# Edge pass: the running maximum and the decay factors move into a PSUM bank, the turned source rows go down to one bank, and the tensor and scalar engines' unit schedules are re-staged

A Trainium2 kernel in raw Bass, reviewed for correctness before it was run.

## The reference

~~~python
import numpy as np
import jax
import jax.numpy as jnp
def _softmax(x, axis=-1):
    return jax.nn.softmax(x, axis=axis)
def _gelu(x):
    return jax.nn.gelu(x, approximate=True)
def _silu(x):
    return jax.nn.silu(x)
def _sigmoid(x):
    return jax.nn.sigmoid(x)
def _layernorm(x, axis=-1, eps=1e-05):
    m = jnp.mean(x, axis=axis, keepdims=True)
    v = jnp.var(x, axis=axis, keepdims=True)
    return (x - m) / jnp.sqrt(v + eps)
def _scatter_add(tgt, idx, src, axis=0):
    return tgt.at[idx].add(src)
def _segment_sum(src, seg, n):
    return jax.ops.segment_sum(src, seg, n)
kernel_name = 'mk_gnn_preln_d1_gnn_r8_719f78'
def setup_inputs(seed: int=0):
    np.random.seed(seed)
    _w = jnp.asarray
    def _rec_inputs():
        import jax
        import jax.numpy as jnp
        _gk = jax.random.key(seed)
        x = -0.000202 + 1 * jax.random.normal(jax.random.fold_in(_gk, 1), (12500, 128), jnp.float32)
        _s = jax.random.randint(jax.random.fold_in(_gk, 2), (100000,), 0, 12500, jnp.int32)
        _d = jax.random.randint(jax.random.fold_in(_gk, 3), (100000,), 0, 12500, jnp.int32)
        _loop = jnp.arange(12500, dtype=jnp.int32)
        src = jnp.concatenate([_s, _d, _loop])
        dst = jnp.concatenate([_d, _s, _loop])
        _o = jnp.argsort(dst, stable=True)
        src = src[_o]
        dst = dst[_o]
        edge_attr_128 = -8.513e-05 + 0.999844 * jax.random.normal(jax.random.fold_in(_gk, 12), (212500, 128), jnp.float32)
        edge_weight1 = jax.random.uniform(jax.random.fold_in(_gk, 13), (212500, 1), jnp.float32, 0.0, 0.999998)
        return (x, src, dst, edge_attr_128, edge_weight1)
    x, src, dst, edge_attr_128, edge_weight1 = _rec_inputs()
    def _L0_gnn_setup():
        import jax, jax.numpy as jnp
        import numpy as np
        import math
        NUM_HEADS = 8
        HEAD_DIM = 16
        SCALE = 1.0 / math.sqrt(HEAD_DIM)
        def _segment_softmax(logits, seg, num):
            m = jax.ops.segment_max(logits, seg, num_segments=num)
            m = jax.lax.stop_gradient(jnp.where(jnp.isfinite(m), m, 0.0))
            e = jnp.exp(logits - m[seg])
            den = jax.ops.segment_sum(e, seg, num_segments=num)
            den = jnp.where(den == 0, 1.0, den)
            return e / den[seg]
        key = jax.random.key(seed)
        ks = jax.random.split(key, 9)
        N, E, F = (6250, 80000, 128)
        node_h = jax.random.normal(ks[0], (N, F), jnp.float32)
        edge_h = jax.random.normal(ks[1], (E, F), jnp.float32)
        distance = jax.random.uniform(ks[2], (E, 1), jnp.float32, minval=0.1, maxval=1.0)
        src = jax.random.randint(ks[3], (E,), 0, N, jnp.int32)
        dst = jax.random.randint(ks[4], (E,), 0, N, jnp.int32)
        def lin(k):
            kw, kb = jax.random.split(k)
            W = jax.random.normal(kw, (F, F), jnp.float32) / math.sqrt(F)
            b = jax.random.normal(kb, (F,), jnp.float32) * 0.02
            return (W, b)
        Wq, bq = lin(ks[5])
        Wk, bk = lin(ks[6])
        Wv, bv = lin(ks[7])
        Wo, bo = lin(ks[8])
        lam = jnp.array(1.0, jnp.float32)
        return dict(node_h=node_h, edge_h=edge_h, distance=distance, Wq=Wq, bq=bq, Wk=Wk, bk=bk, Wv=Wv, bv=bv, Wo=Wo, bo=bo, lam=lam, src=src, dst=dst)
    _L0_gnn_all = _L0_gnn_setup()
    _L0_gnn_in = {k: v for k, v in _L0_gnn_all.items() if k in ('Wq', 'bq', 'Wk', 'bk', 'Wv', 'bv', 'Wo', 'bo', 'lam')}
    del _L0_gnn_all
    return {'x': x, 'src': src, 'dst': dst, 'edge_attr_128': edge_attr_128, 'edge_weight1': edge_weight1, 'L0_gnn_Wq': _L0_gnn_in['Wq'], 'L0_gnn_bq': _L0_gnn_in['bq'], 'L0_gnn_Wk': _L0_gnn_in['Wk'], 'L0_gnn_bk': _L0_gnn_in['bk'], 'L0_gnn_Wv': _L0_gnn_in['Wv'], 'L0_gnn_bv': _L0_gnn_in['bv'], 'L0_gnn_Wo': _L0_gnn_in['Wo'], 'L0_gnn_bo': _L0_gnn_in['bo'], 'L0_gnn_lam': _L0_gnn_in['lam']}
def reference(x, src, dst, edge_attr_128, edge_weight1, L0_gnn_Wq, L0_gnn_bq, L0_gnn_Wk, L0_gnn_bk, L0_gnn_Wv, L0_gnn_bv, L0_gnn_Wo, L0_gnn_bo, L0_gnn_lam):
    import jax
    import jax.numpy as jnp
    def _L0_gnn_ref(node_h, edge_h, distance, Wq, bq, Wk, bk, Wv, bv, Wo, bo, lam, src, dst):
        import jax, jax.numpy as jnp
        import numpy as np
        import math
        NUM_HEADS = 8
        HEAD_DIM = 16
        SCALE = 1.0 / math.sqrt(HEAD_DIM)
        def _segment_softmax(logits, seg, num):
            m = jax.ops.segment_max(logits, seg, num_segments=num)
            m = jax.lax.stop_gradient(jnp.where(jnp.isfinite(m), m, 0.0))
            e = jnp.exp(logits - m[seg])
            den = jax.ops.segment_sum(e, seg, num_segments=num)
            den = jnp.where(den == 0, 1.0, den)
            return e / den[seg]
        N = node_h.shape[0]
        q = (node_h @ Wq.T + bq).reshape(N, NUM_HEADS, HEAD_DIM)
        k = (edge_h @ Wk.T + bk).reshape(-1, NUM_HEADS, HEAD_DIM)
        v = (node_h @ Wv.T + bv).reshape(N, NUM_HEADS, HEAD_DIM)
        qs, qd = (q[src], q[dst])
        in_m = jnp.sum(qs * k, axis=-1)
        out_m = jnp.sum(qd * k, axis=-1)
        diag_m = jnp.sum(qs * qd, axis=-1)
        att = jnp.power(distance, lam)
        score = (_segment_softmax(in_m * SCALE, dst, N) + _segment_softmax(out_m * SCALE, dst, N) + _segment_softmax(diag_m * SCALE, dst, N)) * att
        h = jax.ops.segment_sum(score[..., None] * v[dst], dst, num_segments=N)
        h = h.reshape(N, NUM_HEADS * HEAD_DIM)
        out = h @ Wo.T + bo
        return jax.nn.leaky_relu(out, negative_slope=0.1)
    h = jnp.maximum(_layernorm(x, axis=-1), 0.0)
    x = x + _L0_gnn_ref(h, edge_attr_128, edge_weight1, L0_gnn_Wq, L0_gnn_bq, L0_gnn_Wk, L0_gnn_bk, L0_gnn_Wv, L0_gnn_bv, L0_gnn_Wo, L0_gnn_bo, L0_gnn_lam, src, dst)
    return x
_drawn_inputs = setup_inputs
def setup_inputs(seed=0):
    import zlib
    import numpy as np
    out = dict(_drawn_inputs(seed))
    spreads = {}
    factors = {'L0_gnn_bq': 40.855, 'L0_gnn_bk': 64.0, 'L0_gnn_bv': 3.508, 'L0_gnn_bo': 5.336}
    for name, (base, spread) in spreads.items():
        noise = np.random.default_rng([zlib.crc32(name.encode()), seed]).standard_normal(out[name].shape)
        drawn = base * np.exp(spread * noise) if base else spread * noise
        out[name] = jnp.asarray(drawn.astype(out[name].dtype))
    for name, factor in factors.items():
        out[name] = (out[name] * factor).astype(out[name].dtype)
    return out
~~~

## The kernel before

This version passed the check below.

Parts that the change does not touch are left out, as marked.

~~~python
import itertools
from contextlib import ExitStack
import concourse.bass as bass
from concourse import mybir
ALU = mybir.AluOpType
ACT = mybir.ActivationFunctionType
AX_X = mybir.AxisListType.X
F32 = mybir.dt.float32
I32 = mybir.dt.int32
BF16 = mybir.dt.bfloat16
P = 128
N, E, F = 12500, 212500, 128
H, D = 8, 16
SCALE = 1.0 / D ** 0.5
EPS = 1e-5
SLOPE = 0.1
NT = -(-N // P)
NPAD = P * NT
HALF = NT // 14
NSTEP = NT // HALF
NCH = -(-E // (P * P))
T = NCH * P
EPAD = P * T
SUP = 16
NSUP = P // SUP
GRP = 4
NG = SUP // GRP
QUAD = 4
SLOT = 2
WIDE = GRP // SLOT
KP = P // SLOT
RING = 2 * NG
A = 3
CH = A * H
W1 = P + 1
ROW = 3 * CH
BIG = 2.0 ** 100
NN = NT + 1
NCOL = NCH * NSUP
NQUAD = NCOL // QUAD
NGRP = NCOL * NG
LB = 11
NB = NN // LB
TINY = 2.0 ** -63
# ... lines 45 to 48 left out
def gnn_kernel(nc, x, idx, dst_rows, dst_prev, dst_first, tile_first, ea, dist, wqvT, bqv, wkT, bk, woT, bo, lam,
               ident_in, iota_in, square_in, heads_in, out):
    q_tab = nc.dram_tensor("q_tab", (NPAD + P, F), F32, kind="Internal").ap()
    near_tab = nc.dram_tensor("near_tab", (NSUP * SLOT, 5, WIDE * NG, T), BF16, kind="Internal").ap()
    v_tab = nc.dram_tensor("v_tab", (NPAD, F), F32, kind="Internal").ap()
    pa_tab = nc.dram_tensor("pa_tab", (P, NCH, (A + 1) * W1), F32, kind="Internal").ap()
    state = nc.dram_tensor("state", (EPAD, ROW), F32, kind="Internal").ap()
# ... lines 56 to 60 left out
    with ExitStack() as ctx:
        def sb(name, shape, dt=F32):
            return ctx.enter_context(nc.sbuf_tensor(name, shape, dt))
        def sem(name):
            return ctx.enter_context(nc.semaphore(name))
# ... lines 66 to 82 left out
def node_pass(nc, env):
# ... lines 84 to 89 left out
    NLOAD = 11
    PARTS = (range(0, HALF // 2 + 1), range(HALF // 2 + 1, HALF))
    with ExitStack() as ctx:
        def sb(name, shape, dt=F32):
            return ctx.enter_context(nc.sbuf_tensor(name, shape, dt))
        def psum(name, shape):
            return ctx.enter_context(nc.psum_tensor(name, shape, F32))
        def sem(name):
            return ctx.enter_context(nc.semaphore(name))
# ... lines 99 to 170 left out
        def _(sp):
            def load(k, b):
                need(sp, stat_step, k - 1)
                sp.dma_start(xs[:, bass.ds(k * HALF, HALF), :].rearrange("p t f -> p (t f)"),
                             x_v[:, bass.ds(k * HALF * F, HALF * F)]).then_inc(x_in[b], 16)
            def store(k, b):
                sp.wait_ge(qv_copied, 2 * k + 2)
                sp.dma_start(q_v[:, bass.ds(k * HALF * F, HALF * F)], qs[:, b, :, :]).then_inc(q_out[b], 16)
                sp.dma_start(v_v[:, bass.ds(k * HALF * F, HALF * F)], vs[:, b, :, :]).then_inc(q_out[b], 16)
            load(0, 0)
            load(1, 1)
            sp.dma_start(ident[:, :], env["ident_in"]).then_inc(consts, 16)
            sp.dma_start(nid[:, :], env["iota_in"]).then_inc(consts, 16)
            sp.dma_start(wqv_sb[:, :], env["wqvT"]).then_inc(consts, 16)
            sp.dma_start(bqv_sb[:, :], env["bqv"].to_broadcast([P, 2 * F])).then_inc(consts, 16)
            sp.dma_start(wk_sb[:, :], env["wkT"]).then_inc(consts, 16)
            sp.dma_start(bk_col[:, :], env["bk"]).then_inc(consts, 16)
            sp.dma_start(heads[:, :, :].rearrange("p g m -> p (g m)"), env["heads_in"]).then_inc(consts, 16)
            sp.dma_start(square_sb[:, :, :].rearrange("k s p -> k (s p)"), env["square_in"]).then_inc(consts, 16)
            sp.dma_start(lam_sb[:, :], env["lam"].to_broadcast([P, 1])).then_inc(consts, 16)
            sp.dma_start(dist_sb[:, :], env["dist"]).then_inc(consts, 16)
            sp.dma_start(dst_i[:, 0, :], dst_rows.rearrange("(p c) i -> p (c i)", p=P)).then_inc(dst_in, 16)
            sp.dma_start(dst_i[:, 1, :], dst_prev).then_inc(dst_in, 16)
            sp.dma_start(first_i[:, :], dst_first[:, 0:T].to_broadcast([P, T])).then_inc(first_in, 16)
            load(2, 0)
            load(3, 1)
# ... lines 197 to 211 left out
            for a in range(A - 1):
                sp.dma_start(pa_tab[:, :, a * W1:(a + 1) * W1], pa[:, :, 0, :]).then_inc(pa_out, 16)
            sp.dma_start(pa_tab[:, :, (A - 1) * W1:], pa[:, :, :, :].rearrange("p c k i -> p c (k i)")
                         ).then_inc(pa_out, 16)
# ... lines 216 to 222 left out
        def _(act):
# ... lines 224 to 234 left out
            def copy_turned(k, b):
                act.wait_ge(hT_ready, k + 1)
                need(act, qv_ready, 2 * k - 2)
                nc.scalar.copy(hT[:, b, :, :], hT_ps[:, b, 0:HALF, :]).then_inc(hT_copied, 1)
            act.wait_ge(made, 1)
            spread(0, 0)
# ... lines 241 to 261 left out
            act.wait_ge(ln_ready, 1)
            nc.scalar.activation(power[:, :], clipped[:, :], ACT.Exp, scale=lam_sb[:, 0:1]).then_inc(power_ready, 1)
        @block.tensor
        def _(pe):
            def turn(k, b):
                pe.wait_ge(h_ready, k + 1)
                need(pe, hT_copied, k - 1)
# ... lines 269 to 289 left out
        def _(pool):
            nc.gpsimd.memset(near[:, 3:5, :], 1.0).then_inc(near_ready, 1)
            nc.gpsimd.memset(pa[:, :, 0, 0:1], -BIG).then_inc(pa_ready, 1)
            nc.gpsimd.memset(pa[:, :, 1, 0:1], 0.0).then_inc(pa_ready, 1)
            pool.wait_ge(dst_in, 32)
# ... lines 295 to 312 left out
        def _(dve):
# ... lines 314 to 358 left out
            nc.vector.tensor_scalar(nidh[:, :], nid[:, 0:NCOL], 0.5, None, ALU.add)
            nc.vector.tensor_scalar(lam0[:, :], lam_sb[:, :], 0.0, None, ALU.is_le).then_inc(step, 1)
            pair(0, 2)
            dve.wait_ge(pool_made, 1)
            nc.vector.tensor_tensor(same[:, :], dst_f[:, :], prev_f[:, :], ALU.is_equal).then_inc(step, 1)
            nc.vector.tensor_copy(nfirst[:, 1:2], dst_f[:, 0:1]).then_inc(step, 1)
            dve.wait_ge(step, 3)
            nc.vector.tensor_scalar(pen, by_chunk(same), -1.0, BIG, ALU.add, ALU.mult).then_inc(step, 1)
            nc.vector.tensor_tensor(prev_f[:, :], dst_f[:, :], nfirst[:, 1:2].to_broadcast([P, T]), ALU.is_equal
                                    ).then_inc(step, 1)
# ... lines 369 to 372 left out
            nc.vector.tensor_scalar(nfirst[:, 2:3], nfirst[:, 0:1], float(T), -1.0, ALU.is_equal, ALU.add
                                    ).then_inc(step, 1)
            nc.vector.tensor_scalar(nfirst[:, 3:4], nfirst[:, 0:1], -1.0, None, ALU.add).then_inc(step, 1)
            dve.wait_ge(step, 9)
            nc.vector.scalar_tensor_tensor(out=whole_pen[:, :], in0=nfirst[:, 2:3], scalar=BIG, in1=cont_pen[:, :],
                                           op0=ALU.mult, op1=ALU.add).then_inc(step, 1)
            nc.vector.tensor_copy(at_i[:, 0:1], nfirst[:, 3:4]).then_inc(step, 1)
            dve.wait_ge(step, 11)
            nc.vector.tensor_scalar(at_i[:, 1:2], at_i[:, 0:1], P - 1, None, ALU.bitwise_and).then_inc(step, 1)
            dve.wait_ge(step, 12)
            nc.vector.tensor_copy(at_f[:, 0:1], at_i[:, 1:2]).then_inc(step, 1)
            dve.wait_ge(step, 13)
            nc.vector.tensor_tensor(at_f[:, 1:2], nfirst[:, 3:4], at_f[:, 0:1], ALU.subtract).then_inc(step, 1)
            nc.vector.scalar_tensor_tensor(out=at_f[:, 2:3], in0=at_f[:, 0:1], scalar=float(SUP),
                                           in1=nid[:, NCOL:NCOL + 1], op0=ALU.mult, op1=ALU.add).then_inc(step, 1)
            dve.wait_ge(step, 15)
            nc.vector.scalar_tensor_tensor(out=at_f[:, 0:1], in0=at_f[:, 1:2], scalar=float(P), in1=at_f[:, 2:3],
                                           op0=ALU.mult, op1=ALU.add).then_inc(step, 1)
            dve.wait_ge(step, 16)
            nc.vector.tensor_copy(fix_i[:, :], at_f[:, 0:1]).then_inc(step, 1)
            nc.vector.tensor_scalar(clipped[:, :], dist_sb[:, :], TINY, None, ALU.max).then_inc(clipped_ready, 1)
            nc.vector.tensor_scalar(keep[:, :], dist_sb[:, :], TINY, lam0[:, 0:1], ALU.is_ge, ALU.max
                                    ).then_inc(step, 1)
            dve.wait_ge(pool_made, 2)
            nc.vector.tensor_scalar(high_i, rel2_i[:, :], 0x7FFFFF00, None, ALU.bitwise_and).then_inc(parts_ready, 1)
            nc.vector.tensor_scalar(low_i, rel2_i[:, :], 0xFF, None, ALU.bitwise_and).then_inc(parts_ready, 1)
            with dve.Fori(1, NSTEP // 2 - 2) as w:
                pair(w, 2)
# ... lines 401 to 405 left out
def edge_pass(nc, env):
# ... lines 407 to 413 left out
    with ExitStack() as ctx:
        def sb(name, shape, dt=F32):
            return ctx.enter_context(nc.sbuf_tensor(name, shape, dt))
        def psum(name, shape):
            return ctx.enter_context(nc.psum_tensor(name, shape, F32))
        def sem(name):
            return ctx.enter_context(nc.semaphore(name))
        ea_sb = sb("ea_sb", [P, QUAD, SUP * P])
        idx_sb = sb("idx_sb", [P, QUAD, SUP], I32)
        near_sb = sb("near_sb", [5 * SLOT, QUAD, WIDE * NG, P], BF16)
        pa_sb = sb("pa_sb", [P, QUAD, A + 1, W1])
        window = sb("window", [P, RING, WIDE, SLOT, F])
        onehot = sb("onehot", [P, 2, GRP * P])
        qsrc = sb("qsrc", [P, RING, GRP, F])
        kq = sb("kq", [P, 2, 2, GRP * P])
        prod = sb("prod", [P, 2, A, GRP * P])
        terms = sb("terms", [P, 4, A, W1])
        sums = sb("sums", [P, 2, 3, A, W1])
        diffs = sb("diffs", [P, 2, A, P])
        shifted = sb("shifted", [P, A, P])
        held = sb("held", [P, NSUP, 3, A])
        rows = sb("rows", [P, 2, SUP, ROW])
        sign_out = sb("sign_out", [P, T], BF16)
        signs = sb("signs", [P, NCOL])
        tile_f = sb("tile_f", [P, NN])
        tile_i = sb("tile_i", [P, NN], I32)
        tile_b = sb("tile_b", [P, 2, LB], I32)
        cnt = sb("cnt", [P, NN])
        last_f = sb("last_f", [P, NN])
        edge_i = sb("edge_i", [P, 4, NT], I32)
        edge_f = sb("edge_f", [P, 8, NT])
# ... lines 445 to 449 left out
        ends = part_of(0, 5, P)
        open_ = part_of(5 * P, 3, W1)
        diff, fac, scaled = (part_of(5 * P + 3 * W1 + 2 * P * k, 2, P) for k in range(3))
        carry_t = onehot[0:CH, 0, 0:3 * P].rearrange("p (k n) -> p k n", k=3)
        pens = sb("pens", [P, 2, CH])
        carry = sb("carry", [P, 3, CH])
        fix = sb("fix", [P, 3, CH])
        best = sb("best", [P, CH])
        cdiff = sb("cdiff", [P, 2, CH])
        cfac = sb("cfac", [P, 2, CH])
        part = sb("part", [P, 2, 2, CH])
        fixed = sb("fixed", [P, 3, CH])
        sq_ps = psum("sq_ps", [P, GRP * P])
        k_ps = psum("k_ps", [P, GRP * P])
        qd_ps = psum("qd_ps", [P, SLOT, 2 * WIDE, P])
        qs_ps = psum("qs_ps", [P, 2, GRP * P])
        lg_ps = psum("lg_ps", [P, 4 * P])
        t_ps = psum("t_ps", [P, 4 * P])
        idx_in = [sem(f"idx_in{q}") for q in range(QUAD)]
        near_in = [sem(f"near_in{q}") for q in range(QUAD)]
        ea_in = [sem(f"ea_in{q}") for q in range(QUAD)]
        pa_in = [sem(f"pa_in{q}") for q in range(QUAD)]
        q_in = [sem(f"q_in{r}") for r in range(RING)]
        window_in = [sem(f"window_in{r}") for r in range(RING)]
        squares_ready = sem("squares_ready")
        onehot_ready = sem("onehot_ready")
        k_ready = sem("k_ready")
        k_copied = sem("k_copied")
        qd_ready = sem("qd_ready")
        qd_copied = sem("qd_copied")
        qs_turned = sem("qs_turned")
        kd_ready = sem("kd_ready")
        prods_ready = sem("prods_ready")
        heads_summed = sem("heads_summed")
        logits_copied = sem("logits_copied")
        held_ready = sem("held_ready")
        terms_ready = sem("terms_ready")
        max_ready = sem("max_ready")
        shift_ready = sem("shift_ready")
        diffs_ready = sem("diffs_ready")
        exps_ready = sem("exps_ready")
        weighted_ready = sem("weighted_ready")
        sums_ready = sem("sums_ready")
        sums_turned = sem("sums_turned")
        rows_ready = sem("rows_ready")
        rows_out = [sem("rows_out0"), sem("rows_out1")]
        ones_ready = sem("ones_ready")
        pool_turns = sem("pool_turns1")
        signs_ready = sem("signs_ready")
        step = sem("tile_step")
        edge_step = sem("edge_step")
# ... lines 501 to 536 left out
        def _(sp):
            def unit(h, q):
# ... lines 539 to 561 left out
                sp.dma_start(pa_sb[:, q, :, :].rearrange("p k i -> p (k i)"),
                             pa_tab[bass.ds(u % NSUP * SUP, SUP), bass.ds(u // NSUP, 1), :].to_broadcast(
                                 [SUP, H, (A + 1) * W1])).then_inc(pa_in[q], 16)
            over_units(sp, unit)
            for b in range(2):
                sp.wait_ge(rows_out[b], 16 * (NCOL // 2))
            sp.dma_start(ends_rows[:, :, :].rearrange("p k c -> p (k c)"), state_u[NCOL - NSUP:NCOL, P - 1, :, :]
                         ).then_inc(ends_in, 16)
            sp.wait_ge(ends_in, 16)
        @block.gpsimd
        def _(pool):
# ... lines 573 to 586 left out
            def batch(m, b):
                need(pool, rows_used, m - 1)
                nc.gpsimd.tensor_copy(tile_b[:, b, :], tile_i[:, bass.ds(m * LB, LB)]).then_inc(tiles_copied, 1)
                pool.wait_ge(tiles_copied, m + 1)
                pool.sem_inc(pool_turns, 1)
# ... lines 592 to 596 left out
            for b in range(2):
                pool.wait_ge(k_ready, NG * (NCOL - QUAD + 1 + b))
                batch(b, b)
            with pool.Fori(1, NB // 2) as m:
                batch(2 * m, 0)
                batch(2 * m + 1, 1)
            for b in range(2):
                pool.wait_ge(rows_out[b], 16 * (NCOL // 2))
            pool.indirect_dma_start(out=fix[:, :, :].rearrange("p k c -> p (k c)"), out_offset=None, in_=state,
                                    in_offset=bass.IndirectOffsetOnAxis(ap=fix_i[:, 0:1], axis=0)
# ... lines 607 to 614 left out
        def _(pe):
            def sums_of_heads(h, q, m):
                n = NG * (QUAD * h + q) + m
                g = m % NG
                pe.wait_ge(prods_ready, n + 1)
                if g == 0:
                    need(pe, logits_copied, QUAD * h + q + m // NG)
# ... lines 622 to 637 left out
            def keys(h, q, m):
# ... lines 639 to 642 left out
                need(pe, k_copied, n)
                nc.tensor.matmul(k_ps[:, :], wk_sb[:, :], ea_sb[:, p, g * GRP * P:(g + 1) * GRP * P],
                                 start=True, stop=True).then_inc(k_ready, 1)
            def pick(h, q, m):
                n = NG * (QUAD * h + q) + m
                r, w = slot(q, m)
                pe.wait_ge(window_in[r], 16 * GRP * (2 * h + w + 1))
                need(pe, kd_ready, n)
                pe.wait_ge(onehot_ready, n + 1)
                for w_, s in itertools.product(range(WIDE), range(SLOT)):
                    for half in range(SLOT):
                        k = slice(half * KP, (half + 1) * KP)
                        at = (w_ * SLOT + s) * P
                        t = nc.tensor.matmul(qd_ps[:, half, w_, :], window[k, r, w_, s, :],
                                             onehot[k, m % 2, at:at + P], start=s == 0, stop=s == SLOT - 1)
                t.then_inc(qd_ready, 1)
            def turn(h, q, m):
                n = NG * (QUAD * h + q) + m
                r, w = slot(q, m)
                need(pe, prods_ready, n - 1)
                pe.wait_ge(q_in[r], 16 * GRP * (2 * h + w + 1))
                for j in range(GRP):
                    t = nc.tensor.transpose(qs_ps[:, m % 2, j * P:(j + 1) * P], qsrc[:, r, j, :], ident[:, :])
                t.then_inc(qs_turned, 1)
            def turn_sums(v, b, k):
                if k == 0:
                    pe.wait_ge(max_ready, v + 1)
                else:
                    pe.wait_ge(sums_ready, v + 1)
                need(pe, rows_ready, 3 * v + k)
                for a in range(A):
                    t = nc.tensor.transpose(t_ps[:, a * P:(a + 1) * P], sums[:, b, k, a, 1:W1],
                                            ident[:, :])
                t.then_inc(sums_turned, 1)
            def unit(h, q):
                v = scanned(h, q)
                for g in range(NG):
                    if exists(h, q, g - 1):
                        sums_of_heads(h, q, g - 1)
                    if exists(h, q, g + 2):
                        squares(h, q, g + 2)
                    if exists(h, q, g + 1):
                        keys(h, q, g + 1)
                        pick(h, q, g + 1)
                        turn(h, q, g + 1)
                    if g in (0, 1) and v is not None and (not isinstance(v, int) or v > 0):
                        turn_sums(v - 1, q % 2, 1 + g)
                    if g == 2 and v is not None:
                        turn_sums(v, 1 - q % 2, 0)
            squares(0, 0, 0)
            squares(0, 0, 1)
            keys(0, 0, 0)
            pick(0, 0, 0)
            turn(0, 0, 0)
            over_units(pe, unit)
            sums_of_heads(NQUAD, 0, -1)
            turn_sums(NCOL - 2, 0, 1)
            turn_sums(NCOL - 2, 0, 2)
            for k in range(3):
                turn_sums(NCOL - 1, 1, k)
            pe.wait_ge(ends_in, 16)
            pe.wait_ge(pens_ready, 2)
            for k in range(3):
                nc.tensor.transpose(k_ps[0:CH, k * P:(k + 1) * P], ends_rows[:, k, :], ident[:, :])
            for k in range(2):
                t = nc.tensor.transpose(qd_ps[0:CH, 0, k, :], pens[:, k, :], ident[:, :])
            t.then_inc(ends_turned, 1)
            pe.wait_ge(carry_ready, 3)
            for k in range(3):
                t = nc.tensor.transpose(sq_ps[:, k * CH:(k + 1) * CH], carry_t[:, k, :], ident[0:CH, 0:CH])
            t.then_inc(carry_turned, 1)
        @block.scalar
        def _(act):
            def pick_mask(h, q, m):
                n = NG * (QUAD * h + q) + m
                act.wait_ge(squares_ready, n + 1)
                need(act, qd_ready, n - 1)
                nc.scalar.activation(onehot[:, m % 2, :], sq_ps[:, :], ACT.Relu, bias=1.0, scale=-1.0
                                     ).then_inc(onehot_ready, 1)
            def take_k(h, q, m):
                n = NG * (QUAD * h + q) + m
                act.wait_ge(k_ready, n + 1)
                need(act, prods_ready, n - 1)
                nc.scalar.activation(kq[:, m % 2, 0, :], k_ps[:, :], ACT.Identity, bias=bk_col[:, 0:1]
                                     ).then_inc(k_copied, 1)
            def take_qd(h, q, m):
                n = NG * (QUAD * h + q) + m
                act.wait_ge(qd_ready, n + 1)
                nc.scalar.copy(by_half(kq[:, m % 2, 1, :]), qd_ps[:, :, 0:WIDE, :]).then_inc(qd_copied, 1)
            def count_tiles(u):
                need(act, signs_ready, u)
                nc.scalar.activation(sign_out[:, :], first_f[:, :], ACT.Sign, bias=nidh[:, bass.ds(u, 1)],
                                     scale=-1.0, accum_out=signs[:, bass.ds(u, 1)]).then_inc(signs_ready, 1)
            def take_logits(v):
                act.wait_ge(heads_summed, NG * (v + 1))
                need(act, sums_ready, v)
                nc.scalar.copy(terms[:, 1, :, 1:W1], lg_ps[:, 0:A * P].rearrange("p (a i) -> p a i", a=A)
                               ).then_inc(logits_copied, 1)
                need(act, held_ready, v - 1)
                nc.scalar.copy(terms[:, 1:4, :, 0], held[:, bass.ds(v % NSUP, 1), :, :].rearrange("p s k a -> p (s k) a")
                               ).then_inc(terms_ready, 1)
            def exps(v):
                act.wait_ge(diffs_ready, v + 1)
                nc.scalar.activation(terms[:, 0:3:2, :, 1:W1], diffs[:, :, :, :], ACT.Exp, scale=SCALE
                                     ).then_inc(exps_ready, 1)
            def take_rows(v, b, k):
                act.wait_ge(sums_turned, 3 * v + k + 1)
                if k == 0:
                    need(act, rows_out[b], 16 * (v // 2))
                nc.scalar.copy(rows[:, b, :, k * CH:(k + 1) * CH].rearrange("p r (a h) -> p a r h", a=A),
                               t_ps[:, 0:A * P].rearrange("p (a r h) -> p a r h", a=A, h=H)
                               ).then_inc(rows_ready, 1)
            def hold(v, b):
                nc.scalar.copy(held[:, bass.ds(v % NSUP, 1), :, :].rearrange("p s k a -> p (s k) a"),
                               sums[:, b, :, :, P]).then_inc(held_ready, 1)
            def store(v, b):
                act.wait_ge(rows_ready, 3 * (v + 1))
                act.dma_start(state_u[bass.ds(v, 1), :, :, :].rearrange("u p r k -> (u p) (r k)"),
                              rows[:, b, :, :].rearrange("p r k -> p (r k)")).then_inc(rows_out[b], 16)
            def finish_unit(v, b):
                take_rows(v, b, 2)
                hold(v, b)
                store(v, b)
            def unit(h, q):
                v = scanned(h, q)
                for g in range(NG):
                    if exists(h, q, g + 2):
                        pick_mask(h, q, g + 2)
                    if exists(h, q, g + 1):
                        take_k(h, q, g + 1)
                        take_qd(h, q, g + 1)
                    done = v is not None and (not isinstance(v, int) or v > 0)
                    if g == 0 and v is not None:
                        take_logits(v)
                    if g == 1:
                        if done:
                            take_rows(v - 1, q % 2, 1)
                        count_tiles(QUAD * h + q)
                    if g == 2 and done:
                        finish_unit(v - 1, q % 2)
                    if g == 2 and v is not None:
                        exps(v)
                    if g == 3 and v is not None:
                        take_rows(v, 1 - q % 2, 0)
            act.wait_ge(ones_ready, 3)
            pick_mask(0, 0, 0)
            pick_mask(0, 0, 1)
            take_k(0, 0, 0)
            take_qd(0, 0, 0)
            over_units(act, unit)
            take_logits(NCOL - 1)
            take_rows(NCOL - 2, 0, 1)
            finish_unit(NCOL - 2, 0)
            exps(NCOL - 1)
            take_rows(NCOL - 1, 1, 0)
            take_rows(NCOL - 1, 1, 1)
            finish_unit(NCOL - 1, 1)
            act.wait_ge(diff_ready, 1)
            nc.scalar.activation(fac, diff, ACT.Exp, scale=SCALE).then_inc(fac_ready, 1)
            act.wait_ge(cdiff_ready, 1)
            nc.scalar.activation(cfac[:, :, :], cdiff[:, :, :], ACT.Exp, scale=SCALE).then_inc(cfac_ready, 1)
            for b in range(2):
                act.wait_ge(rows_out[b], 16 * (NCOL // 2))
        @block.vector
        def _(dve):
            nc.vector.memset(held[:, :, 0, :], -BIG).then_inc(ones_ready, 1)
            nc.vector.memset(held[:, :, 1:3, :], 0.0).then_inc(ones_ready, 1)
            nc.vector.memset(terms[:, 0, :, 0:1], 0.0).then_inc(ones_ready, 1)
            def products(h, q, g):
                n = NG * (QUAD * h + q) + g
                dve.wait_ge(k_copied, n + 1)
                dve.wait_ge(qd_copied, n + 1)
                need(dve, heads_summed, n - 1)
                nc.vector.tensor_tensor(by_half(prod[:, g % 2, 2, :]), by_half(kq[:, g % 2, 0, :]),
                                        qd_ps[:, :, 0:WIDE, :], ALU.mult).then_inc(kd_ready, 1)
                dve.wait_ge(qs_turned, n + 1)
                nc.vector.tensor_tensor(prod[:, g % 2, 0:2, :],
                                        qs_ps[:, g % 2, :].unsqueeze(1).to_broadcast([P, 2, GRP * P]),
                                        kq[:, g % 2, :, :], ALU.mult).then_inc(prods_ready, 1)
            def running_max(v, p, n, b):
                dve.wait_ge(terms_ready, v + 1)
                dve.wait_ge(pa_in[p], 16 * n)
                need(dve, sums_turned, 3 * (v - 1))
                need(dve, held_ready, v - 1)
                pen = pa_sb[:, p, 0:A, :]
                nc.vector.tensor_tensor_scan(sums[:, b, 0, :, :].rearrange("p a i -> p (a i)"),
                                             pen.rearrange("p a i -> p (a i)"),
                                             terms[:, 1, :, :].rearrange("p a i -> p (a i)"), -BIG, ALU.add, ALU.max
                                             ).then_inc(max_ready, 1)
                dve.wait_ge(max_ready, v + 1)
                nc.vector.tensor_tensor(shifted[:, :, :], sums[:, b, 0, :, 0:P],
                                        pen[:, :, 1:W1], ALU.add).then_inc(shift_ready, 1)
                nc.vector.tensor_tensor(diffs[:, 1, :, :], terms[:, 1, :, 1:W1], sums[:, b, 0, :, 1:W1], ALU.subtract)
                dve.wait_ge(shift_ready, v + 1)
                nc.vector.tensor_tensor(diffs[:, 0, :, :], shifted[:, :, :], sums[:, b, 0, :, 1:W1], ALU.subtract
                                        ).then_inc(diffs_ready, 1)
            def running_sums(v, p, b):
                dve.wait_ge(exps_ready, v + 1)
                nc.vector.tensor_tensor(terms[:, 3, :, 1:W1], terms[:, 2, :, 1:W1],
                                        pa_sb[:, p, A, 1:W1].unsqueeze(1).to_broadcast([P, A, P]), ALU.mult
                                        ).then_inc(weighted_ready, 1)
                dve.wait_ge(weighted_ready, v + 1)
                for k in (1, 2):
                    s = nc.vector.tensor_tensor_scan(sums[:, b, k, :, :].rearrange("p a i -> p (a i)"),
                                                     terms[:, 0, :, :].rearrange("p a i -> p (a i)"),
                                                     terms[:, k + 1, :, :].rearrange("p a i -> p (a i)"), 0.0,
                                                     ALU.mult, ALU.add)
                s.then_inc(sums_ready, 1)
            def find_tiles():
                dve.wait_ge(signs_ready, NN)
                nc.vector.tensor_scalar(last_f[:, :], signs[:, 0:NN], 0.5, T // 2 - 1.0, ALU.mult, ALU.add
                                        ).then_inc(step, 1)
                dve.wait_ge(step, 1)
                nc.vector.tensor_scalar(tile_f[:, :], last_f[:, :], 0.0, None, ALU.max).then_inc(step, 1)
                dve.wait_ge(step, 2)
                nc.vector.tensor_copy(tile_i[:, :], tile_f[:, :]).then_inc(tiles_ready, 1)
            def unit(h, q):
                v = scanned(h, q)
                if isinstance(h, int) and QUAD * h + q == NCOL - 2:
                    find_tiles()
                p, n = (q - 1) % QUAD, h + (q + QUAD - 1) // QUAD
                for g in range(NG):
                    products(h, q, g)
                    if g == 1 and v is not None:
                        running_max(v, p, n, 1 - q % 2)
                    if g == 3 and v is not None:
# ... lines 869 to 914 left out
            def join_fix():
                dve.wait_ge(join_step, 6)
                dve.wait_ge(fix_in, 16)
                nc.vector.tensor_tensor(best[:, :], carry[:, 0, :], fix[:, 0, :], ALU.max).then_inc(join_step, 1)
                dve.wait_ge(join_step, 7)
                nc.vector.tensor_tensor(cdiff[:, 0, :], carry[:, 0, :], best[:, :], ALU.subtract)
# ... lines 921 to 931 left out
            def place(m0, m1):
# ... lines 933 to 940 left out
                dve.wait_ge(edge_step, 2)
                nc.vector.tensor_scalar(low_i, e_i, P - 1, None, ALU.bitwise_and).then_inc(edge_step, 1)
                dve.wait_ge(edge_step, 3)
                nc.vector.tensor_copy(low, low_i).then_inc(edge_step, 1)
                dve.wait_ge(edge_step, 4)
                nc.vector.tensor_tensor(tile, at, low, ALU.subtract).then_inc(edge_step, 1)
                dve.wait_ge(edge_step, 5)
                nc.vector.tensor_scalar(row, tile, 1.0 / (P * NCH), 0.5 / NCH - 0.5, ALU.mult, ALU.add
# ... lines 949 to 956 left out
                dve.wait_ge(edge_step, 9)
                nc.vector.tensor_scalar(over, left, float(T), None, ALU.is_ge).then_inc(edge_step, 1)
                dve.wait_ge(edge_step, 10)
                nc.vector.tensor_tensor(row, row, over, ALU.add).then_inc(edge_step, 1)
# ... lines 961 to 964 left out
                dve.wait_ge(edge_step, 13)
                nc.vector.tensor_scalar(four_i, row_i, SUP - 1, None, ALU.bitwise_and).then_inc(edge_step, 1)
                dve.wait_ge(edge_step, 14)
                nc.vector.tensor_copy(four, four_i).then_inc(edge_step, 1)
                dve.wait_ge(edge_step, 15)
                nc.vector.tensor_tensor(sofar, left, row, ALU.add).then_inc(edge_step, 1)
                dve.wait_ge(edge_step, 16)
                nc.vector.tensor_tensor(sofar, sofar, four, ALU.subtract).then_inc(edge_step, 1)
                dve.wait_ge(edge_step, 17)
                nc.vector.scalar_tensor_tensor(out=four, in0=low, scalar=float(SUP), in1=four, op0=ALU.mult,
# ... lines 975 to 979 left out
                nc.vector.tensor_copy(last_i[:, m0 + 1:m1 + 1], at).then_inc(edge_step, 1)
            nc.vector.tensor_copy(pens[:, 0, :], whole_pen[:, 0:1].to_broadcast([P, CH])).then_inc(pens_ready, 1)
            nc.vector.tensor_copy(pens[:, 1, :], cont_pen[:, 0:1].to_broadcast([P, CH])).then_inc(pens_ready, 1)
            nc.vector.memset(open_[:, 0, 0:1], -BIG)
            nc.vector.memset(open_[:, 1:3, 0:1], 0.0)
# ... lines 985 to 998 left out
def out_pass(nc, env):
    ident, last_i, has, state, x_v, v_v, out_v = (env[k] for k in (
        "ident", "last_i", "has", "state", "x_v", "v_v", "out_v"))
    with ExitStack() as ctx:
        def sb(name, shape, dt=F32):
            return ctx.enter_context(nc.sbuf_tensor(name, shape, dt))
        def psum(name, shape):
            return ctx.enter_context(nc.psum_tensor(name, shape, F32))
        def sem(name):
            return ctx.enter_context(nc.semaphore(name))
# ... lines 1009 to 1041 left out
        def _(sp):
            def load(w):
                for b in range(2):
                    k = 2 * w + b
                    need(sp, res_ready, k - 1)
                    sp.dma_start(xs[:, b, :, :], x_v[:, bass.ds(k * HALF * F, HALF * F)]).then_inc(in_sem[b], 16)
                    sp.dma_start(vs[:, b, :, :], v_v[:, bass.ds(k * HALF * F, HALF * F)]).then_inc(in_sem[b], 16)
            sp.dma_start(wo_sb[:, :], env["woT"]).then_inc(wo_in, 16)
            sp.dma_start(bo_sb[:, :], env["bo"].to_broadcast([P, F])).then_inc(wo_in, 16)
            load(0)
            with sp.Fori(1, NSTEP // 2) as w:
# ... lines 1053 to 1065 left out
        def _(pe):
            def turn(k, b):
                pe.wait_ge(hv_ready, k + 1)
                for j in range(HALF):
# ... lines 1070 to 1087 left out
        def _(act):
            def copy(k, b):
                act.wait_ge(hvT_ready, k + 1)
                nc.scalar.copy(hvT[:, b, :, :], hT_ps[:, b, 0:HALF, :]).then_inc(hvT_copied, 1)
            def store(k, b):
                act.wait_ge(res_ready, k + 1)
                act.dma_start(out_v[:, bass.ds(k * HALF * F, HALF * F)], res[:, b, :, :]).then_inc(res_out[b], 16)
            copy(0, 0)
            copy(1, 1)
# ... lines 1097 to 1106 left out
        def _(dve):
# ... lines 1108 to 1130 left out
            def finish(k, w, b):
                dve.wait_ge(z_ready, k + 1)
                nc.vector.tensor_tensor(z[:, :, :], z_ps[:, b, 0:HALF, :],
                                        bo_sb[:, None, :].to_broadcast([P, HALF, F]), ALU.add).then_inc(z_step, 1)
                dve.wait_ge(z_step, k + 1)
                nc.vector.scalar_tensor_tensor(out=y[:, :, :], in0=z[:, :, :], scalar=SLOPE, in1=z[:, :, :],
                                               op0=ALU.mult, op1=ALU.max).then_inc(y_step, 1)
                dve.wait_ge(y_step, k + 1)
                need(dve, res_out[b], 16 * w)
# ... lines 1140 to 1160 left out
def kernel(**inputs):
# ... lines 1162 to 1207 left out
    for name, a in arrays.items():
        a = np.ascontiguousarray(a)
        feeds[f"in_{name}"] = a
        args.append(nc.dram_tensor(f"in_{name}", a.shape, mybir.dt.from_np(a.dtype), kind="ExternalInput").ap())
    args.append(nc.dram_tensor("out_0", (NPAD, F), F32, kind="ExternalOutput").ap())
# ... lines 1213 to 1216 left out
~~~

## The change

The change shortens the vector engine's scans by keeping the running maximum, and later the factor exp(shifted − max), in a PSUM tensor `max_ps` instead of SBUF. To free the bank, `qs_ps` becomes single-buffered and each group's transposes run at the start of that group. The scalar engine copies the maximum to `sums[:, b, 0]` for the row transposes, then overwrites `max_ps` with the factors. `terms` loses one plane, and a constant −BIG column in `diffs` makes the first factor of each of the `A` blocks zero.

~~~diff
--- before.py
+++ after.py
@@ -426,11 +426,11 @@
         onehot = sb("onehot", [P, 2, GRP * P])
         qsrc = sb("qsrc", [P, RING, GRP, F])
         kq = sb("kq", [P, 2, 2, GRP * P])
         prod = sb("prod", [P, 2, A, GRP * P])
-        terms = sb("terms", [P, 4, A, W1])
+        terms = sb("terms", [P, 3, A, W1])
         sums = sb("sums", [P, 2, 3, A, W1])
-        diffs = sb("diffs", [P, 2, A, P])
+        diffs = sb("diffs", [P, 2, A, W1])
         shifted = sb("shifted", [P, A, P])
         held = sb("held", [P, NSUP, 3, A])
         rows = sb("rows", [P, 2, SUP, ROW])
         sign_out = sb("sign_out", [P, T], BF16)
@@ -461,9 +461,10 @@
         fixed = sb("fixed", [P, 3, CH])
         sq_ps = psum("sq_ps", [P, GRP * P])
         k_ps = psum("k_ps", [P, GRP * P])
         qd_ps = psum("qd_ps", [P, SLOT, 2 * WIDE, P])
-        qs_ps = psum("qs_ps", [P, 2, GRP * P])
+        qs_ps = psum("qs_ps", [P, GRP * P])
+        max_ps = psum("max_ps", [P, A, W1])
         lg_ps = psum("lg_ps", [P, 4 * P])
         t_ps = psum("t_ps", [P, 4 * P])
         idx_in = [sem(f"idx_in{q}") for q in range(QUAD)]
         near_in = [sem(f"near_in{q}") for q in range(QUAD)]
@@ -484,8 +485,9 @@
         logits_copied = sem("logits_copied")
         held_ready = sem("held_ready")
         terms_ready = sem("terms_ready")
         max_ready = sem("max_ready")
+        max_copied = sem("max_copied")
         shift_ready = sem("shift_ready")
         diffs_ready = sem("diffs_ready")
         exps_ready = sem("exps_ready")
         weighted_ready = sem("weighted_ready")
@@ -658,16 +660,16 @@
                 t.then_inc(qd_ready, 1)
             def turn(h, q, m):
                 n = NG * (QUAD * h + q) + m
                 r, w = slot(q, m)
-                need(pe, prods_ready, n - 1)
+                need(pe, prods_ready, n)
                 pe.wait_ge(q_in[r], 16 * GRP * (2 * h + w + 1))
                 for j in range(GRP):
-                    t = nc.tensor.transpose(qs_ps[:, m % 2, j * P:(j + 1) * P], qsrc[:, r, j, :], ident[:, :])
+                    t = nc.tensor.transpose(qs_ps[:, j * P:(j + 1) * P], qsrc[:, r, j, :], ident[:, :])
                 t.then_inc(qs_turned, 1)
             def turn_sums(v, b, k):
                 if k == 0:
-                    pe.wait_ge(max_ready, v + 1)
+                    pe.wait_ge(max_copied, v + 1)
                 else:
                     pe.wait_ge(sums_ready, v + 1)
                 need(pe, rows_ready, 3 * v + k)
                 for a in range(A):
@@ -676,25 +678,24 @@
                 t.then_inc(sums_turned, 1)
             def unit(h, q):
                 v = scanned(h, q)
                 for g in range(NG):
+                    turn(h, q, g)
                     if exists(h, q, g - 1):
                         sums_of_heads(h, q, g - 1)
                     if exists(h, q, g + 2):
                         squares(h, q, g + 2)
                     if exists(h, q, g + 1):
                         keys(h, q, g + 1)
                         pick(h, q, g + 1)
-                        turn(h, q, g + 1)
-                    if g in (0, 1) and v is not None and (not isinstance(v, int) or v > 0):
-                        turn_sums(v - 1, q % 2, 1 + g)
-                    if g == 2 and v is not None:
+                    if g in (1, 2) and v is not None and (not isinstance(v, int) or v > 0):
+                        turn_sums(v - 1, q % 2, g)
+                    if g == 3 and v is not None:
                         turn_sums(v, 1 - q % 2, 0)
             squares(0, 0, 0)
             squares(0, 0, 1)
             keys(0, 0, 0)
             pick(0, 0, 0)
-            turn(0, 0, 0)
             over_units(pe, unit)
             sums_of_heads(NQUAD, 0, -1)
             turn_sums(NCOL - 2, 0, 1)
             turn_sums(NCOL - 2, 0, 2)
@@ -735,17 +736,18 @@
                                      scale=-1.0, accum_out=signs[:, bass.ds(u, 1)]).then_inc(signs_ready, 1)
             def take_logits(v):
                 act.wait_ge(heads_summed, NG * (v + 1))
                 need(act, sums_ready, v)
-                nc.scalar.copy(terms[:, 1, :, 1:W1], lg_ps[:, 0:A * P].rearrange("p (a i) -> p a i", a=A)
+                nc.scalar.copy(terms[:, 0, :, 1:W1], lg_ps[:, 0:A * P].rearrange("p (a i) -> p a i", a=A)
                                ).then_inc(logits_copied, 1)
                 need(act, held_ready, v - 1)
-                nc.scalar.copy(terms[:, 1:4, :, 0], held[:, bass.ds(v % NSUP, 1), :, :].rearrange("p s k a -> p (s k) a")
+                nc.scalar.copy(terms[:, 0:3, :, 0], held[:, bass.ds(v % NSUP, 1), :, :].rearrange("p s k a -> p (s k) a")
                                ).then_inc(terms_ready, 1)
-            def exps(v):
+            def exps(v, b):
                 act.wait_ge(diffs_ready, v + 1)
-                nc.scalar.activation(terms[:, 0:3:2, :, 1:W1], diffs[:, :, :, :], ACT.Exp, scale=SCALE
-                                     ).then_inc(exps_ready, 1)
+                nc.scalar.copy(sums[:, b, 0, :, :], max_ps[:, :, :]).then_inc(max_copied, 1)
+                nc.scalar.activation(terms[:, 1, :, 1:W1], diffs[:, 1, :, 1:W1], ACT.Exp, scale=SCALE)
+                nc.scalar.activation(max_ps[:, :, :], diffs[:, 0, :, :], ACT.Exp, scale=SCALE).then_inc(exps_ready, 1)
             def take_rows(v, b, k):
                 act.wait_ge(sums_turned, 3 * v + k + 1)
                 if k == 0:
                     need(act, rows_out[b], 16 * (v // 2))
@@ -773,28 +775,29 @@
                         take_qd(h, q, g + 1)
                     done = v is not None and (not isinstance(v, int) or v > 0)
                     if g == 0 and v is not None:
                         take_logits(v)
+                    if g == 0 and done:
+                        take_rows(v - 1, q % 2, 0)
                     if g == 1:
-                        if done:
-                            take_rows(v - 1, q % 2, 1)
                         count_tiles(QUAD * h + q)
+                    if g == 2 and v is not None:
+                        exps(v, 1 - q % 2)
                     if g == 2 and done:
+                        take_rows(v - 1, q % 2, 1)
+                    if g == 3 and done:
                         finish_unit(v - 1, q % 2)
-                    if g == 2 and v is not None:
-                        exps(v)
-                    if g == 3 and v is not None:
-                        take_rows(v, 1 - q % 2, 0)
             act.wait_ge(ones_ready, 3)
             pick_mask(0, 0, 0)
             pick_mask(0, 0, 1)
             take_k(0, 0, 0)
             take_qd(0, 0, 0)
             over_units(act, unit)
             take_logits(NCOL - 1)
+            take_rows(NCOL - 2, 0, 0)
             take_rows(NCOL - 2, 0, 1)
             finish_unit(NCOL - 2, 0)
-            exps(NCOL - 1)
+            exps(NCOL - 1, 1)
             take_rows(NCOL - 1, 1, 0)
             take_rows(NCOL - 1, 1, 1)
             finish_unit(NCOL - 1, 1)
             act.wait_ge(diff_ready, 1)
@@ -806,9 +809,9 @@
         @block.vector
         def _(dve):
             nc.vector.memset(held[:, :, 0, :], -BIG).then_inc(ones_ready, 1)
             nc.vector.memset(held[:, :, 1:3, :], 0.0).then_inc(ones_ready, 1)
-            nc.vector.memset(terms[:, 0, :, 0:1], 0.0).then_inc(ones_ready, 1)
+            nc.vector.memset(diffs[:, 0, :, 0:1], -BIG).then_inc(ones_ready, 1)
             def products(h, q, g):
                 n = NG * (QUAD * h + q) + g
                 dve.wait_ge(k_copied, n + 1)
                 dve.wait_ge(qd_copied, n + 1)
@@ -816,37 +819,37 @@
                 nc.vector.tensor_tensor(by_half(prod[:, g % 2, 2, :]), by_half(kq[:, g % 2, 0, :]),
                                         qd_ps[:, :, 0:WIDE, :], ALU.mult).then_inc(kd_ready, 1)
                 dve.wait_ge(qs_turned, n + 1)
                 nc.vector.tensor_tensor(prod[:, g % 2, 0:2, :],
-                                        qs_ps[:, g % 2, :].unsqueeze(1).to_broadcast([P, 2, GRP * P]),
+                                        qs_ps[:, :].unsqueeze(1).to_broadcast([P, 2, GRP * P]),
                                         kq[:, g % 2, :, :], ALU.mult).then_inc(prods_ready, 1)
             def running_max(v, p, n, b):
                 dve.wait_ge(terms_ready, v + 1)
                 dve.wait_ge(pa_in[p], 16 * n)
                 need(dve, sums_turned, 3 * (v - 1))
                 need(dve, held_ready, v - 1)
                 pen = pa_sb[:, p, 0:A, :]
-                nc.vector.tensor_tensor_scan(sums[:, b, 0, :, :].rearrange("p a i -> p (a i)"),
+                nc.vector.tensor_tensor_scan(max_ps[:, :, :].rearrange("p a i -> p (a i)"),
                                              pen.rearrange("p a i -> p (a i)"),
-                                             terms[:, 1, :, :].rearrange("p a i -> p (a i)"), -BIG, ALU.add, ALU.max
+                                             terms[:, 0, :, :].rearrange("p a i -> p (a i)"), -BIG, ALU.add, ALU.max
                                              ).then_inc(max_ready, 1)
                 dve.wait_ge(max_ready, v + 1)
-                nc.vector.tensor_tensor(shifted[:, :, :], sums[:, b, 0, :, 0:P],
+                nc.vector.tensor_tensor(shifted[:, :, :], max_ps[:, :, 0:P],
                                         pen[:, :, 1:W1], ALU.add).then_inc(shift_ready, 1)
-                nc.vector.tensor_tensor(diffs[:, 1, :, :], terms[:, 1, :, 1:W1], sums[:, b, 0, :, 1:W1], ALU.subtract)
+                nc.vector.tensor_tensor(diffs[:, 1, :, 1:W1], terms[:, 0, :, 1:W1], max_ps[:, :, 1:W1], ALU.subtract)
                 dve.wait_ge(shift_ready, v + 1)
-                nc.vector.tensor_tensor(diffs[:, 0, :, :], shifted[:, :, :], sums[:, b, 0, :, 1:W1], ALU.subtract
+                nc.vector.tensor_tensor(diffs[:, 0, :, 1:W1], shifted[:, :, :], max_ps[:, :, 1:W1], ALU.subtract
                                         ).then_inc(diffs_ready, 1)
             def running_sums(v, p, b):
                 dve.wait_ge(exps_ready, v + 1)
-                nc.vector.tensor_tensor(terms[:, 3, :, 1:W1], terms[:, 2, :, 1:W1],
+                nc.vector.tensor_tensor(terms[:, 2, :, 1:W1], terms[:, 1, :, 1:W1],
                                         pa_sb[:, p, A, 1:W1].unsqueeze(1).to_broadcast([P, A, P]), ALU.mult
                                         ).then_inc(weighted_ready, 1)
                 dve.wait_ge(weighted_ready, v + 1)
                 for k in (1, 2):
                     s = nc.vector.tensor_tensor_scan(sums[:, b, k, :, :].rearrange("p a i -> p (a i)"),
-                                                     terms[:, 0, :, :].rearrange("p a i -> p (a i)"),
-                                                     terms[:, k + 1, :, :].rearrange("p a i -> p (a i)"), 0.0,
+                                                     max_ps[:, :, :].rearrange("p a i -> p (a i)"),
+                                                     terms[:, k, :, :].rearrange("p a i -> p (a i)"), 0.0,
                                                      ALU.mult, ALU.add)
                 s.then_inc(sums_ready, 1)
             def find_tiles():
                 dve.wait_ge(signs_ready, NN)
~~~

## The check

The check is the build for the chip, then a run in the instruction-level simulator with its race detector on. The run must end, and the outputs must be finite and agree with the reference within bounds. The ways it can end:

A. it passes
B. a data race: two accesses to the same memory (SBUF, PSUM or DRAM) that nothing orders, a PSUM bank conflict among them
C. a semaphore race: a wait that different increments can meet, or an increment or clear that is not ordered with a wait and can change what the wait sees
D. deadlock or hang: instructions wait on each other for ever, whether the build finds the cycle, the simulator stops, or the run times out
E. NaN or inf turns up in an output or on the way
F. wrong values: finite, but they differ from the reference by more than the check allows
G. a read of memory that was never written or still holds another tile's data, or an access out of bounds
H. the build refuses the kernel: no space, an operand or instruction that the hardware rules do not allow, or a check of the builder such as low-precision accumulation
I. the chip stops the program with an error

## The review, before the run

NCOL = 104 units, NG = 4 groups (416 in all). In unit u the scan works on v = u−1.

**`max_ps` layout (least trust).** Every other visible PSUM tensor of this pass fills whole banks: sq 1, k 1, qd 2, qs 1, lg 1, t 1, which is 7. `max_ps` is `[P, A, W1]`, 387 fp32 or 1548 bytes, declared before `lg_ps` and `t_ps`. If each raw PSUM tensor gets its own bank, the total is exactly 8. If the allocator packed by bytes, `lg_ps` would start 1548 bytes into bank 5 and its outputs would cross a bank. No visible line decides this. Padding `lg_ps` to `4 * P` may be habit.

**`max_ps` ordering.**
- The DVE scan writes it, and three subtractions and additions read it. `diffs_ready` then releases ACT's copy and its overwrite.
- `exps_ready` releases the two sum scans.
- The next scan, for v+1, waits on `terms_ready`. ACT raises that only after `need(act, sums_ready, v)`, so the old factors have been read.
- ACT's copy reads `max_ps` and its own later activation overwrites it with no wait between them. This is a write after a read on one in-order engine, with another activation in between. It is the second doubt.
- The Exp into `terms[:, 1]` carries no increment, but the next ACT instruction's `exps_ready` covers it. DVE already relies on this for `diffs[:, 1]` and for the first of the two scans.

**`sums[:, b, 0]`.** ACT now writes it.
- Earlier readers are the transposes of v−2, covered by ACT's waits on `sums_turned`, and `hold(v-2)`, covered by `need(act, held_ready, v - 1)`.
- PE waits `max_copied >= v + 1`. The later `hold(v)` comes after `sums_turned >= 3v+3`, so it sees the copy.

**`qs_ps`, one bank.** `turn(n)` needs `prods_ready >= n`, so DVE has finished group n−1. Products(n) waits for `qs_turned >= n + 1`. There are 416 turns: the prologue turn is gone, and each unit turns g = 0..3 unconditionally. `pick(n)` still precedes `turn(n)` on PE.

**Deadlock trace, unit u.**
- PE g=0 finishes the heads of v. ACT g=0 takes the logits and then rows (v−1, 0), turned in unit u−1 at g=3.
- PE g=1 turns (v−1, 1). It needs `rows_ready >= 3(v-1)+1`, already given at ACT g=0.
- DVE runs the maximum after products(1). ACT g=2 runs `exps(v)` and then rows (v−1, 1). PE g=2 turns (v−1, 2).
- ACT g=3 finishes v−1. Its earlier waits there need squares, keys and picks that PE issues before `turn_sums(v, 0)`, and DVE's products of g=2.
- `turn_sums(v, 0)` needs `max_copied >= v+1` (ACT g=2) and `rows_ready >= 3v` (ACT g=3). There is no cycle.

**Tail.** PE has already done (102, 0) in unit 103. ACT's added `take_rows(NCOL - 2, 0, 0)` matches it. `turn_sums(103, 0)` needs `max_copied` 104 from `exps(NCOL - 1, 1)` and `rows_ready` 309 from `finish_unit(102)`. Totals are 312 row copies and 104 maximum copies. Parities hold: 102 uses buffer 0 and 103 uses buffer 1.

**Indices and initial data.** Logits, exponentials and weighted terms are now planes 0, 1, 2. Column 0 of each comes from `held`. The sum scans read planes `k` = 1, 2. `diffs[:, 0, :, 0:1]` is set to −BIG before `ones_ready` reaches 3, and later writes start at column 1. Its Exp is 0, the old constant.

**Hardware rules.** Every DVE instruction has at most one PSUM tensor input. All DVE and ACT writes to PSUM are fp32. GpSimd does not touch `max_ps`. The Trainium skill's PSUM page allows each of these.

**Numerics.** Unchanged: an fp32 copy and the same two exponentials. SBUF use falls.

The hidden ring waits on `qsrc` were not visible. Turning later within the same PE order is safe if they use `qs_turned` or a product semaphore.

A 0.63, B 0.12, C 0.02, D 0.05, E 0.01, F 0.03, G 0.02, H 0.11, I 0.01.

Forecast: A.

## The result

The version failed with a data race.

~~~text
RaceCondition: Single-core race (core 0)
WRITE(max_ps) without proper synchronization with prior op READ(max_ps) which is Activation instruction #158, but this WRITE is only synchronized with Activation instructions through #153.
Prior Instruction I-5534 : ACT TensorCopy wait:S[diffs_ready]>=1 out=[dt.float32@sums_set:[[2322, 128], [1, 387]]] in=[dt.float32@max_ps_set:[[387, 128], [1, 387]]]  update:S[max_copied]++1
Current Instruction I-5536 : ACT Activation out=[dt.float32@max_ps_set:[[387, 128], [1, 387]]] in=[dt.float32@diffs_set:[[774, 128], [1, 387]], 0, 0.25, 0] func=ActivationFunctionType.Exp  update:S[exps_ready]++1
~~~

## The repair

A later version passed the same check. Against the failing version:

~~~diff
--- before.py
+++ after.py
@@ -740,18 +740,19 @@
                 nc.scalar.copy(terms[:, 0, :, 1:W1], lg_ps[:, 0:A * P].rearrange("p (a i) -> p a i", a=A)
                                ).then_inc(logits_copied, 1)
                 need(act, held_ready, v - 1)
                 nc.scalar.copy(terms[:, 0:3, :, 0], held[:, bass.ds(v % NSUP, 1), :, :].rearrange("p s k a -> p (s k) a")
                                ).then_inc(terms_ready, 1)
             def exps(v, b):
                 act.wait_ge(diffs_ready, v + 1)
                 nc.scalar.copy(sums[:, b, 0, :, :], max_ps[:, :, :]).then_inc(max_copied, 1)
                 nc.scalar.activation(terms[:, 1, :, 1:W1], diffs[:, 1, :, 1:W1], ACT.Exp, scale=SCALE)
+                act.wait_ge(max_copied, v + 1)
                 nc.scalar.activation(max_ps[:, :, :], diffs[:, 0, :, :], ACT.Exp, scale=SCALE).then_inc(exps_ready, 1)
             def take_rows(v, b, k):
                 act.wait_ge(sums_turned, 3 * v + k + 1)
                 if k == 0:
                     need(act, rows_out[b], 16 * (v // 2))
                 nc.scalar.copy(rows[:, b, :, k * CH:(k + 1) * CH].rearrange("p r (a h) -> p a r h", a=A),
                                t_ps[:, 0:A * P].rearrange("p (a r h) -> p a r h", a=A, h=H)
                                ).then_inc(rows_ready, 1)
             def hold(v, b):
~~~

## Why

**The fault.** It sits in the rewritten `exps`, on one engine:

- `nc.scalar.copy(sums[:, b, 0, :, :], max_ps[:, :, :]).then_inc(max_copied, 1)` reads all 387 columns of `max_ps`.
- The Exp into `terms[:, 1, :, 1:W1]` follows. It touches neither `max_ps` nor any semaphore.
- `nc.scalar.activation(max_ps[:, :, :], diffs[:, 0, :, :], ACT.Exp, scale=SCALE)` then writes the same 387 columns.

The only wait in the function is `act.wait_ge(diffs_ready, v + 1)`, before the copy. It shows that DVE has finished with the maximum. It cannot show that the copy has finished, because the copy comes after it. `max_copied` marks the end of the copy, but in this version only PE waits for it, in `turn_sums`. The write therefore has only program order behind it, and the race detector does not count program order on ACT as completion.

**The message.** The read is the copy: output in `sums_set`, input `max_ps_set`, update of `max_copied`. Its wait is `diffs_ready` >= 1, so v = 0, the first call. The write is the Exp, which updates `exps_ready`. The instruction numbers I-5534 and I-5536 leave room for the middle Exp between them. The printed Exp line carries no wait.

The tool says the write is synchronized with ACT through #153, while the copy is #158. One reading fits, though the message does not print it:

- Counting back from the copy, four ACT instructions precede it: `take_qd`, `take_k` and `pick_mask` of g = 2, and `count_tiles` of g = 1. The fifth back is `take_qd` of g = 1.
- That one is known complete through other engines. It raises `qd_copied`, DVE's `products` waits for that and raises `kd_ready`, and PE's `pick` waits for that and raises `qd_ready`. ACT's next `take_qd` waits on `qd_ready`.
- Nothing later comes back to ACT before the write.

The earlier version had no such pair. Its `exps` held one activation, from `diffs` to `terms`, and the maximum already stood in `sums`. The pair appeared when one PSUM buffer was given two successive contents with ACT as both last reader and next writer.

**The repair.** It is one line, `act.wait_ge(max_copied, v + 1)`, before the Exp into `max_ps`. Only the copy increments `max_copied`, once per call, so the value v + 1 means the copy of this v is complete. This is a real completion order, so it cures the hazard rather than silencing the check. It cannot deadlock: the copy stands earlier on ACT and waits only for `diffs_ready`. Because the wait follows the middle Exp, that Exp can still overlap the copy.

Nothing else in the repair changed, and that version passed. So the `max_ps` layout, the single `qs_ps` bank, the moved turns, the row schedule and the tail are not the fault under this check. A wait on a semaphore attached to the middle Exp might also do. That is not run, and the runs do not settle whether the checker would accept it.

## On a chip

Nothing shown measures a write after a read on ScalarE, so harm on a chip is not settled, and no chip run is shown. By the Trainium skill's "ScalarE: Activation LUTs" page, back-to-back activations overlap by about 93 ns, while the 384-element Exp in between would take roughly 500 ns, so an overwrite before the copy has read its data looks unlikely. If it did happen, `sums[:, b, 0]` could hold factors in place of maxima in the columns overwritten too early.

## The review in hindsight

The review named the cause and chose another letter. It wrote: "ACT's copy reads `max_ps` and its own later activation overwrites it with no wait between them." It then let the pair pass as "a write after a read on one in-order engine, with another activation in between", and gave B only 0.12.

The unchecked assumption was that in-order issue counts as ordering for the race detector. The code already argued against that. ACT waits on its own increments in `need(act, signs_ready, u)` and `need(act, held_ready, v - 1)`. DVE does the same in `dve.wait_ge(max_ready, v + 1)`, straight after its own scan. At those places the kernel does not rely on program order on one engine. `max_copied` existed with the right count, and no ACT line waited for it.

The place named as least trusted, the bank layout of `max_ps`, was sound under this check: the repaired version kept it and passed. The deadlock trace, the tail counts and the `qs_ps` order also held.

## What to carry to other kernels

When a buffer takes on a second content, list its last readers and its next writer, and do this also where both are on the same engine. Here an instruction in between that carried no wait ordered nothing for the race detector; a wait on the reader's own completion semaphore, at the count of that read, did. The Trainium skill's "VectorE: DVE Perf Modes" page reports stale same-engine reads after writes where no semaphore stood between two consecutive instructions, so program order should not be taken as completion. A doubt that ends in "no wait between them" should weigh in the forecast as a race.
